# A change to a kernel

A Trainium2 kernel in Tile. Each change is traced through the code before it is run; then its result is given, and at the end why.

## The reference

~~~python
import numpy as np
import jax
import jax.numpy as jnp
def _softmax(x, axis=-1):
    return jax.nn.softmax(x, axis=axis)
def _gelu(x):
    return jax.nn.gelu(x, approximate=True)
def _silu(x):
    return jax.nn.silu(x)
def _sigmoid(x):
    return jax.nn.sigmoid(x)
def _layernorm(x, axis=-1, eps=1e-05):
    m = jnp.mean(x, axis=axis, keepdims=True)
    v = jnp.var(x, axis=axis, keepdims=True)
    return (x - m) / jnp.sqrt(v + eps)
def _scatter_add(tgt, idx, src, axis=0):
    return tgt.at[idx].add(src)
def _segment_sum(src, seg, n):
    return jax.ops.segment_sum(src, seg, n)
kernel_name = 'mk_gnn_resnorm_d2_gnn_r16_6e7d3a'
def setup_inputs(seed: int=0):
    np.random.seed(seed)
    _w = jnp.asarray
    def _rec_inputs():
        import jax
        import jax.numpy as jnp
        _gk = jax.random.key(seed)
        x = -0.0006008 + 1.001 * jax.random.normal(jax.random.fold_in(_gk, 1), (6250, 256), jnp.float32)
        src = jax.random.randint(jax.random.fold_in(_gk, 2), (100000,), 0, 6250, jnp.int32)
        dst = jnp.minimum((6250 * jax.random.uniform(jax.random.fold_in(_gk, 3), (100000,)) ** 2.0).astype(jnp.int32), 99999)
        _o = jnp.argsort(dst, stable=True)
        src = src[_o]
        dst = dst[_o]
        edge_attr_64 = -9.77346e-05 + 0.999888 * jax.random.normal(jax.random.fold_in(_gk, 12), (100000, 64), jnp.float32)
        return (x, src, dst, edge_attr_64)
    x, src, dst, edge_attr_64 = _rec_inputs()
    def _L0_gnn_setup():
        import jax, jax.numpy as jnp
        import numpy as np
        N_NODES = 625
        N_EDGES = 20000
        D = 256
        key = jax.random.key(seed)
        k1, k2, k3, k4, k5 = jax.random.split(key, 5)
        x = jax.random.normal(k1, (N_NODES, D), dtype=jnp.float32)
        src = jax.random.randint(k2, (N_EDGES,), 0, N_NODES, dtype=jnp.int32)
        dst = jax.random.randint(k3, (N_EDGES,), 0, N_NODES, dtype=jnp.int32)
        s = 1.0 / np.sqrt(D)
        theta_w = jax.random.uniform(k4, (D, D), jnp.float32, -s, s)
        theta_b = jnp.zeros((D,), jnp.float32)
        phi_w = jax.random.uniform(k5, (D, D), jnp.float32, -s, s)
        phi_b = jnp.zeros((D,), jnp.float32)
        return {'x': x, 'src': src, 'dst': dst, 'theta_w': theta_w, 'theta_b': theta_b, 'phi_w': phi_w, 'phi_b': phi_b}
    _L0_gnn_all = _L0_gnn_setup()
    _L0_gnn_in = {k: v for k, v in _L0_gnn_all.items() if k in ('theta_w', 'theta_b', 'phi_w', 'phi_b')}
    del _L0_gnn_all
    def _L1_gnn_setup():
        import jax, jax.numpy as jnp
        import numpy as np
        N_NODES = 3125
        N_EDGES = 50000
        FEAT = 256
        EDIM = 64
        OUT = 256
        key = jax.random.key(seed)
        ks = jax.random.split(key, 12)
        s_in = 1.0 / np.sqrt(FEAT)
        s_u = 1.0 / np.sqrt(OUT + EDIM)
        s_ro = 1.0 / np.sqrt(OUT)
        return {'x': jax.random.normal(ks[0], (N_NODES, FEAT), jnp.float32), 'he': jax.random.normal(ks[1], (N_EDGES, EDIM), jnp.float32), 'src': jax.random.randint(ks[2], (N_EDGES,), 0, N_NODES, jnp.int32), 'dst': jax.random.randint(ks[3], (N_EDGES,), 0, N_NODES, jnp.int32), 'W_in': jax.random.normal(ks[4], (FEAT, OUT), jnp.float32) * s_in, 'b_in': jnp.zeros((OUT,), jnp.float32), 'W_u0': jax.random.normal(ks[5], (OUT + EDIM, OUT), jnp.float32) * s_u, 'b_u0': jnp.zeros((OUT,), jnp.float32), 'W_u1': jax.random.normal(ks[6], (OUT + EDIM, OUT), jnp.float32) * s_u, 'b_u1': jnp.zeros((OUT,), jnp.float32), 'W_ro': jax.random.normal(ks[7], (OUT, OUT), jnp.float32) * s_ro, 'b_ro': jnp.zeros((OUT,), jnp.float32)}
    _L1_gnn_all = _L1_gnn_setup()
    _L1_gnn_in = {k: v for k, v in _L1_gnn_all.items() if k in ('W_in', 'b_in', 'W_u0', 'b_u0', 'W_u1', 'b_u1', 'W_ro', 'b_ro')}
    del _L1_gnn_all
    return {'x': x, 'src': src, 'dst': dst, 'edge_attr_64': edge_attr_64, 'L0_gnn_theta_w': _L0_gnn_in['theta_w'], 'L0_gnn_theta_b': _L0_gnn_in['theta_b'], 'L0_gnn_phi_w': _L0_gnn_in['phi_w'], 'L0_gnn_phi_b': _L0_gnn_in['phi_b'], 'L1_gnn_W_in': _L1_gnn_in['W_in'], 'L1_gnn_b_in': _L1_gnn_in['b_in'], 'L1_gnn_W_u0': _L1_gnn_in['W_u0'], 'L1_gnn_b_u0': _L1_gnn_in['b_u0'], 'L1_gnn_W_u1': _L1_gnn_in['W_u1'], 'L1_gnn_b_u1': _L1_gnn_in['b_u1'], 'L1_gnn_W_ro': _L1_gnn_in['W_ro'], 'L1_gnn_b_ro': _L1_gnn_in['b_ro']}
def reference(x, src, dst, edge_attr_64, L0_gnn_theta_w, L0_gnn_theta_b, L0_gnn_phi_w, L0_gnn_phi_b, L1_gnn_W_in, L1_gnn_b_in, L1_gnn_W_u0, L1_gnn_b_u0, L1_gnn_W_u1, L1_gnn_b_u1, L1_gnn_W_ro, L1_gnn_b_ro):
    import jax
    import jax.numpy as jnp
    def _L0_gnn_ref(x, src, dst, theta_w, theta_b, phi_w, phi_b):
        import jax, jax.numpy as jnp
        import numpy as np
        N_NODES = 625
        N_EDGES = 20000
        D = 256
        x_src = x[src]
        x_dst = x[dst]
        theta_x = (x_dst - x_src) @ theta_w.T + theta_b
        phi_x = x_src @ phi_w.T + phi_b
        e = jax.nn.relu(theta_x + phi_x)
        out = jax.ops.segment_max(e, dst, num_segments=x.shape[0])
        return jnp.where(jnp.isfinite(out), out, 0.0)
    def _L1_gnn_ref(x, he, src, dst, W_in, b_in, W_u0, b_u0, W_u1, b_u1, W_ro, b_ro):
        import jax, jax.numpy as jnp
        import numpy as np
        N_NODES = 3125
        N_EDGES = 50000
        FEAT = 256
        EDIM = 64
        OUT = 256
        n = x.shape[0]
        hv = x @ W_in + b_in
        deg = jax.ops.segment_sum(jnp.ones_like(dst, jnp.float32), dst, num_segments=n)
        has_in = (deg > 0)[:, None]
        for W, b in ((W_u0, b_u0), (W_u1, b_u1)):
            m = jnp.concatenate([hv[src], he], axis=-1)
            m = jax.nn.relu(m @ W + b)
            msg = jax.ops.segment_max(m, dst, num_segments=n)
            hv = jnp.where(has_in, msg + hv, hv)
        return jax.nn.relu(hv @ W_ro + b_ro)
    x = _layernorm(x + _L0_gnn_ref(x, src, dst, L0_gnn_theta_w, L0_gnn_theta_b, L0_gnn_phi_w, L0_gnn_phi_b), axis=-1)
    x = _layernorm(x + _L1_gnn_ref(x, edge_attr_64, src, dst, L1_gnn_W_in, L1_gnn_b_in, L1_gnn_W_u0, L1_gnn_b_u0, L1_gnn_W_u1, L1_gnn_b_u1, L1_gnn_W_ro, L1_gnn_b_ro), axis=-1)
    return x
_drawn_inputs = setup_inputs
def setup_inputs(seed=0):
    import zlib
    import numpy as np
    out = dict(_drawn_inputs(seed))
    spreads = {'L0_gnn_theta_b': (0.0, 0.1),
     'L0_gnn_phi_b': (0.0, 0.1),
     'L1_gnn_b_in': (0.0, 0.1),
     'L1_gnn_b_u0': (0.0, 0.1),
     'L1_gnn_b_u1': (0.0, 0.338),
     'L1_gnn_b_ro': (0.0, 0.315)}
    factors = {}
    for name, (base, spread) in spreads.items():
        noise = np.random.default_rng([zlib.crc32(name.encode()), seed]).standard_normal(out[name].shape)
        drawn = base * np.exp(spread * noise) if base else spread * noise
        out[name] = jnp.asarray(drawn.astype(out[name].dtype))
    for name, factor in factors.items():
        out[name] = (out[name] * factor).astype(out[name].dtype)
    return out
~~~

## The kernel

This version passes the check below. Parts that the changes do not touch are left out, as marked.

~~~python
from contextlib import ExitStack
import concourse.bass as bass
import concourse.tile as tile
from concourse import mybir
from concourse._compat import with_exitstack
from concourse.ap import dram_disjoint_views
F32 = mybir.dt.float32
BF16 = mybir.dt.bfloat16
I32 = mybir.dt.int32
AF = mybir.ActivationFunctionType
OP = mybir.AluOpType
AX = mybir.AxisListType
PSUM = bass.MemoryType.PSUM
DRAM = bass.MemoryType.DRAM
P = 128
N = 6250
D = 256
DE = 64
E = 100000
NT = 49
K = 8
GE = P * K
NG = -(-E // GE)
EP = NG * GE
STEPS = EP // P
W = DE + 2
# ... lines 27 to 40 stand in the diff
        return max(b for b in range(NB) if P * FIRST[b] <= max(p, 0))
    return near(P * t, -SLACK), near(P * (t + 1), SLACK)
SPAN = [span(t) for t in range(NT)]
@with_exitstack
def any_order(
    ctx: ExitStack, tc: tile.TileContext, x, xT, src, dst, he, th_wT, th_b, ph_wT, ph_b,
    w_in, b_in, w_u0, b_u0, w_u1, b_u1, w_ro, b_ro, out,
):
    nc = tc.nc
    const = ctx.enter_context(tc.tile_pool(name="any_const", bufs=1))
    dram = ctx.enter_context(tc.tile_pool(name="any_dram", bufs=1, space=DRAM))
    psum = ctx.enter_context(tc.tile_pool(name="any_psum", bufs=2, space=PSUM))
    jmp = const.tile([P, P], I32)
    nc.gpsimd.iota(jmp, pattern=[[1, P]], base=0, channel_multiplier=-1)
    ident = const.tile([P, P], F32)
    nc.vector.tensor_scalar(ident, jmp, 0.0, None, OP.is_equal)
    below = const.tile([P, P], F32)
    nc.vector.tensor_scalar(below, jmp, 0.0, None, OP.is_lt)
    above = const.tile([P, P], F32)
    nc.vector.tensor_scalar(above, jmp, 0.0, None, OP.is_gt)
    part_i = const.tile([P, 1], I32)
    nc.gpsimd.iota(part_i, pattern=[[0, 1]], base=0, channel_multiplier=1)
    part = const.tile([P, 1], F32)
    nc.vector.tensor_copy(part, part_i)
    col_i = const.tile([P, P], I32)
    nc.gpsimd.iota(col_i, pattern=[[1, P]], base=0, channel_multiplier=0)
    col = const.tile([P, P], BF16)
    nc.vector.tensor_copy(col, col_i)
    ones = const.tile([P, NT], F32)
    nc.vector.memset(ones, 1.0)
    eps = const.tile([P, 1], F32)
    nc.vector.memset(eps, EPS)
    low = const.tile([P, D], F32)
    nc.vector.memset(low, -BIG)
    rows = nc.dram_tensor("any_rows", [EP, W], F32, kind="Internal").ap()
    ways = dram_disjoint_views(rows, K)
    S = dram.tile([EP, D], F32, name="S_any")
    table = [dram.tile([N, D], F32, name=f"any_table{r}") for r in range(3)]
# ... lines 79 to 81 left out
    has = const.tile([P, NT], F32)
    end_i = const.tile([P, NT], I32)
    car_i = const.tile([P, NT], I32)
    lim = const.tile([P, STEPS], F32)
    lim2 = const.tile([P, P], F32)
    order = const.tile([P, STEPS, 2], I32)
    def height(t):
        return min(P, N - t * P)
    def broadcast(v, name):
        t = const.tile([P, D], F32, name=name)
        nc.scalar.dma_start(t, v.partition_broadcast(P))
        return t
    def weight(w, name):
        t = const.tile([P, 2, D], F32, name=name)
        nc.scalar.dma_start(t, w.rearrange("(k p) f -> p k f", p=P))
        return t
    tb = broadcast(th_b, "tb")
    pb = broadcast(ph_b, "pb")
    nc.vector.tensor_add(tb, tb, pb)
    bin_sb = broadcast(b_in, "bin_sb")
    bu = [broadcast(b_u0, "bu0"), broadcast(b_u1, "bu1")]
    bro = broadcast(b_ro, "bro")
    win_sb = weight(w_in, "win_sb")
    wu = [weight(w_u0[:D, :], "wu0"), weight(w_u1[:D, :], "wu1")]
    wro_sb = weight(w_ro, "wro_sb")
    thph = const.tile([P, 2, 2, D], F32)
# ... lines 108 to 111 left out
    for r, w in enumerate((w_u0, w_u1)):
        t = const.tile([P, 2, D], F32, name=f"whe{r}")
        nc.vector.memset(t, 0.0)
        for s in range(2):
            nc.scalar.dma_start(t[s * DE:(s + 1) * DE, s, :], w[D:, :])
        whe.append(t)
    with tc.tile_pool(name="any_sort1", bufs=1) as one, tc.tile_pool(name="any_sort", bufs=2) as pool:
        full = NG - 1
        rest = (E - full * GE) // K
        d_i = one.tile([P, NG, K], I32)
        s_i = one.tile([P, NG, K], I32)
        nc.vector.memset(d_i[:, full, :], PAD)
        nc.vector.memset(s_i[:, full, :], 0)
        for t, a in ((d_i, dst), (s_i, src)):
            nc.sync.dma_start(t[:, :full, :], a[:full * GE].rearrange("(g p j) -> p g j", p=P, j=K))
            nc.sync.dma_start(t[:rest, full, :], a[full * GE:].rearrange("(p j) -> p j", j=K))
        d_f = one.tile([P, NG * K], F32)
        nc.vector.tensor_copy(d_f, d_i.rearrange("p g j -> p (g j)"))
        bits = one.tile([P, NG * K], I32)
        lo = one.tile([P, NG * K], BF16)
        hi = one.tile([P, NG * K], BF16)
        nc.vector.tensor_scalar(bits, d_i.rearrange("p g j -> p (g j)"), P - 1, None, OP.bitwise_and)
        nc.vector.tensor_copy(lo, bits)
        nc.vector.tensor_scalar(bits, d_i.rearrange("p g j -> p (g j)"), 7, None, OP.arith_shift_right)
        nc.vector.tensor_copy(hi, bits)
        def one_hot(g):
            cut = slice(g * K, (g + 1) * K)
            ol = pool.tile([P, K, P], BF16, name="ol")
            nc.vector.tensor_tensor(ol, col.unsqueeze(1).to_broadcast([P, K, P]),
                                    lo[:, cut].unsqueeze(2).to_broadcast([P, K, P]), OP.is_equal)
            oh = pool.tile([P, K, NT], BF16, name="oh")
            nc.vector.tensor_tensor(oh, col[:, :NT].unsqueeze(1).to_broadcast([P, K, NT]),
                                    hi[:, cut].unsqueeze(2).to_broadcast([P, K, NT]), OP.is_equal)
            return ol, oh
        hist = psum.tile([P, 512], F32, tag="a", name="hist")
        for g in range(NG):
            ol, oh = one_hot(g)
            for j in range(K):
                nc.tensor.matmul(hist[:, :NT], ol[:, j, :], oh[:, j, :], start=(g == 0 and j == 0),
                                 stop=(g == NG - 1 and j == K - 1))
# ... lines 152 to 156 left out
        before = psum.tile([P, 512], F32, tag="a", name="before")
# ... lines 158 to 167 left out
        quot_i = one.tile([P, NT], I32)
        nc.vector.tensor_scalar(quot_i, end, 1.0 / STEPS, None, OP.mult)
# ... lines 170 to 173 left out
        nc.vector.scalar_tensor_tensor(over, owner, float(STEPS), end, OP.mult, OP.subtract)
        nc.vector.tensor_scalar(fix, over, 0.0, None, OP.is_gt)
        nc.vector.tensor_sub(owner, owner, fix)
        nc.vector.scalar_tensor_tensor(over, owner, float(STEPS), end, OP.mult, OP.subtract)
        nc.vector.tensor_scalar(fix, over, -float(STEPS), None, OP.is_le)
        nc.vector.tensor_add(owner, owner, fix)
        cross = one.tile([P, NT], F32)
        nc.vector.scalar_tensor_tensor(cross, owner, float(STEPS), start, OP.mult, OP.is_gt)
# ... lines 182 to 186 left out
        for g in range(NG):
            n = P if g < full else rest
            row = pool.tile([P, GE], I32, name="row")
            if g == full:
                nc.vector.memset(row, PAD)
            nc.sync.dma_start(row[:, :n * K], dst[g * GE:g * GE + n * K].partition_broadcast(P))
            line = pool.tile([P, K, W], F32, name="line", bufs=4)
            if g == full:
                nc.vector.memset(line[:, :, :DE], 0.0)
            nc.sync.dma_start(line[:n, :, :DE], he[g * GE:g * GE + n * K, :].rearrange("(p j) f -> p j f", j=K))
            line_i = line.bitcast(I32)
            nc.scalar.copy(line_i[:, :, DE], s_i[:, g, :])
            nc.scalar.copy(line_i[:, :, DE + 1], d_i[:, g, :])
            ol, oh = one_hot(g)
            row_lo = pool.tile([P, GE], I32, name="row_lo")
            nc.vector.tensor_scalar(row_lo, row, P - 1, None, OP.bitwise_and)
            olT = pool.tile([P, K, P], F32, name="olT")
            nc.vector.tensor_scalar(olT, row_lo.rearrange("p (q j) -> p j q", j=K), part, None, OP.is_equal)
            delta = psum.tile([P, 512], F32, tag="b", name="delta")
# ... lines 206 to 226 left out
            pos = pool.tile([P, K], I32, name="pos", bufs=4)
# ... lines 228 to 234 left out
        keep = one.tile([P, STEPS], F32)
# ... lines 236 to 242 left out
        nc.sync.dma_start(last[1:, :], rows_i.rearrange("(p s) w -> p s w", p=P)[:P - 1, STEPS - 1, DE + 1:])
        link = one.tile([P, 1], F32)
        nc.vector.tensor_tensor(link, last, order[:, 0, 1:2], OP.is_equal)
        nc.vector.tensor_mul(link, link, whole)
        nc.vector.tensor_scalar(link, link, 2.0 * BIG, -BIG, OP.mult, OP.add)
        link_p = psum.tile([P, 512], F32, tag="a", name="link_p")
        nc.tensor.transpose(link_p[:, :P], link.to_broadcast([P, P]), ident)
        nc.vector.tensor_copy(lim2, link_p[:, :P])
    node = ctx.enter_context(tc.tile_pool(name="any_node", bufs=1))
    x_sb = node.tile([P, NT, D], F32)
    h_sb = node.tile([P, NT, D], F32)
    early = ctx.enter_context(tc.tile_pool(name="any_early", bufs=1))
    for t in range(NT):
# ... lines 256 to 258 left out
        nc.scalar.dma_start(xt[:, :, :n], xT.rearrange("(k p) n -> p k n", p=P)[:, :, t * P:t * P + n])
        ps = psum.tile([P, 512], F32, tag="c", name="ps0", bufs=4)
        for k in range(2):
            nc.tensor.matmul(ps[:n, :], xt[:, k, :n], thph[:, k].rearrange("p a f -> p (a f)"),
                             start=(k == 0), stop=(k == 1))
        g0 = early.tile([P, D], F32, name="g", bufs=2)
        nc.scalar.copy(g0[:n], ps[:n, :D])
        nc.vector.tensor_add(h_sb[:n, t, :], ps[:n, D:], tb[:n])
        nc.scalar.dma_start(table[0][t * P:t * P + n, :], g0[:n])
    work = ctx.enter_context(tc.tile_pool(name="any_work", bufs=2))
    def edges(r):
        S_v = S.rearrange("(p s) f -> p s f", p=P)
        R_v = rows.rearrange("(p s) w -> p s w", p=P)
        prev = None
        for c in range(STEPS // K):
            run = work.tile([P, K, D], F32, name="run", bufs=2)
            for j in range(K):
                s = c * K + j
                nc.gpsimd.indirect_dma_start(
                    out=run[:, j, :], out_offset=None, in_=table[r],
                    in_offset=bass.IndirectOffsetOnAxis(ap=order[:, s, 0:1], axis=0))
            if r > 0:
                hr = work.tile([P, K, DE], F32, name="hr", bufs=3)
                nc.scalar.dma_start(hr, R_v[:, c * K:(c + 1) * K, :DE])
                hp = psum.tile([P, 512], F32, tag="a", name="hp")
                for q in range(K // 2):
                    nc.tensor.transpose(hp[:, q * P:(q + 1) * P], hr[:, 2 * q:2 * q + 2, :].rearrange("p s f -> p (s f)"), ident)
                hT = work.tile([P, K // 2, P], F32, name="hT")
                nc.scalar.copy(hT.rearrange("p q e -> p (q e)"), hp)
                for q in range(K // 2):
                    ps = psum.tile([P, 512], F32, tag="c", name="psh", bufs=4)
                    nc.tensor.matmul(ps, hT[:, q, :], whe[r - 1].rearrange("p s f -> p (s f)"),
                                     start=True, stop=True)
                    two = run[:, 2 * q:2 * q + 2, :].rearrange("p s f -> p (s f)")
                    nc.vector.tensor_add(two, two, ps)
            for j in range(K):
                s = c * K + j
                if s:
                    nc.vector.scalar_tensor_tensor(run[:, j, :], prev, lim[:, s:s + 1], run[:, j, :],
# ... lines 298 to 300 left out
        lp = psum.tile([P, 512], F32, tag="b", name="lp")
        for k in range(2):
            nc.tensor.transpose(lp[:, k * P:(k + 1) * P], prev[:, k * P:(k + 1) * P], ident)
        cT = work.tile([P, 2, P], F32, name="cT")
        for k in range(2):
            nc.vector.tensor_tensor_scan(cT[:, k, :], lim2, lp[:, k * P:(k + 1) * P], -BIG, OP.min, OP.max)
        cp = psum.tile([P, 512], F32, tag="b", name="cp")
        for k in range(2):
            nc.tensor.transpose(cp[:, k * P:(k + 1) * P], cT[:, k, :], ident)
        cs = work.tile([P, D], F32, name="cs")
        nc.vector.tensor_copy(cs, cp[:, :D])
        nc.sync.dma_start(carry[r][:P, :], cs)
    def best(r, t, n):
        m = work.tile([P, D], F32, name="m", bufs=3)
        nc.gpsimd.indirect_dma_start(out=m[:n], out_offset=None, in_=S,
                                     in_offset=bass.IndirectOffsetOnAxis(ap=end_i[:n, t:t + 1], axis=0))
        v = work.tile([P, D], F32, name="v", bufs=3)
# ... lines 318 to 321 left out
    def norm(dest, a, n):
        st = work.tile([P, nc.vector.BN_STATS_DIM], F32, name="st")
        nc.vector.bn_stats(st[:n], a)
        mv = work.tile([P, nc.vector.BN_AGGR_DIM], F32, name="mv")
        nc.vector.bn_aggr(mv[:n], st[:n])
        sd = work.tile([P, 1], F32, name="sd")
        nc.scalar.activation(sd[:n], mv[:n, 1:2], AF.Sqrt, bias=eps[:n])
        rs = work.tile([P, 1], F32, name="rs")
        nc.vector.reciprocal(rs[:n], sd[:n])
        nc.vector.tensor_scalar(dest, a, mv[:n, 0:1], rs[:n], OP.subtract, OP.mult)
    def project(a, n, w):
        tp = psum.tile([P, 512], F32, tag="b", name="tp")
        for k in range(2):
            nc.tensor.transpose(tp[:, k * P:k * P + n], a[:, k * P:(k + 1) * P], ident[:n, :n])
        aT = work.tile([P, 2, P], F32, name="aT", bufs=3)
        nc.scalar.copy(aT[:, :, :n], tp[:, :2 * P].rearrange("p (k e) -> p k e", k=2)[:, :, :n])
        ps = psum.tile([P, 512], F32, tag="c", name="psp", bufs=4)
        for k in range(2):
            nc.tensor.matmul(ps[:n, :D], aT[:, k, :n], w[:, k, :], start=(k == 0), stop=(k == 1))
        return ps[:n, :D]
    def to_table(r, t, n):
        ps = project(h_sb[:n, t, :], n, wu[r - 1])
        g1 = work.tile([P, D], F32, name="g", bufs=3)
        nc.vector.tensor_add(g1[:n], ps, bu[r - 1][:n])
        nc.scalar.dma_start(table[r][t * P:t * P + n, :], g1[:n])
    edges(0)
    for t in range(NT):
        n = height(t)
        m = best(0, t, n)
        nc.vector.tensor_add(m[:n], m[:n], h_sb[:n, t, :])
        nc.vector.tensor_scalar(m[:n], m[:n], 0.0, has[:n, t:t + 1], OP.max, OP.mult)
        nc.vector.tensor_add(m[:n], m[:n], x_sb[:n, t, :])
        norm(x_sb[:n, t, :], m[:n], n)
        ps = project(x_sb[:n, t, :], n, win_sb)
        nc.vector.tensor_add(h_sb[:n, t, :], ps, bin_sb[:n])
        to_table(1, t, n)
    for r in (1, 2):
        edges(r)
        for t in range(NT):
# ... lines 361 to 363 left out
            nc.vector.tensor_add(h_sb[:n, t, :], h_sb[:n, t, :], m[:n])
            if r == 1:
                to_table(2, t, n)
            else:
                ps = project(h_sb[:n, t, :], n, wro_sb)
                o = work.tile([P, D], F32, name="g", bufs=3)
                nc.vector.tensor_add(o[:n], ps, bro[:n])
                nc.vector.scalar_tensor_tensor(o[:n], o[:n], 0.0, x_sb[:n, t, :], OP.max, OP.add)
                y = work.tile([P, D], F32, name="y")
                norm(y[:n], o[:n], n)
                nc.sync.dma_start(out[t * P:t * P + n, :], y[:n])
@with_exitstack
def gnn_kernel(
    ctx: ExitStack, tc: tile.TileContext, x, xT, src, dst, he, th_wT, th_b, ph_wT, ph_b,
    w_in, b_in, w_u0, b_u0, w_u1, b_u1, w_ro, b_ro, pos, heT, xTn, xn, w_inT, out,
):
    nc = tc.nc
    const = ctx.enter_context(tc.tile_pool(name="const", bufs=1))
    dram = ctx.enter_context(tc.tile_pool(name="dram", bufs=1, space=DRAM))
    table = [dram.tile([ROWS, D], F32, name=f"table{r}") for r in range(3)]
    jmp = const.tile([P, P], I32)
    nc.gpsimd.iota(jmp, pattern=[[1, P]], base=0, channel_multiplier=-1)
    ident = const.tile([P, P], F32)
    nc.vector.tensor_scalar(ident, jmp, 0.0, None, OP.is_equal)
    above = const.tile([P, P], F32)
    nc.vector.tensor_scalar(above, jmp, 0.0, None, OP.is_gt)
    every = const.tile([P, P], F32)
    nc.vector.memset(every, 1.0)
    col_i = const.tile([P, P], I32)
    nc.gpsimd.iota(col_i, pattern=[[1, P]], base=0, channel_multiplier=0)
    col = const.tile([P, P], BF16)
    nc.vector.tensor_copy(col, col_i)
    col_f = const.tile([P, P], F32)
    nc.vector.tensor_copy(col_f, col_i)
    floor = const.tile([1, NB], F32)
    nc.vector.memset(floor, 0.0)
    ceil = const.tile([1, NB], F32)
    nc.vector.memset(ceil, float(PAD))
    for b in range(1, NB):
        done = [t for t in range(NT) if SPAN[t][1] < b]
        ahead = [t for t in range(NT) if SPAN[t][0] >= b]
        if done:
            nc.vector.memset(floor[:, b:b + 1], float(P * (done[-1] + 1)))
        if ahead:
# ... lines 408 to 439 stand in the diff
            out_of = pro.tile([1, 2, NB], F32, name="out_of", bufs=1)
            nc.vector.tensor_tensor(out_of[:, 0, :], fd[0:1, :], floor, OP.is_lt)
            nc.vector.tensor_tensor(out_of[:, 1, :], fd[0:1, :], ceil, OP.is_gt)
            bad = pro.tile([1, 1], F32, name="bad", bufs=1)
            nc.vector.tensor_reduce(bad, out_of.rearrange("p a b -> p (a b)"), AX.X, OP.max)
            nc.vector.tensor_max(downs[0:1, :], downs[0:1, :], bad)
# ... lines 446 to 452 stand in the diff
                "p (b s) -> p b s", s=BLOCKS[0]), AX.X, OP.min)
# ... lines 454 to 460 stand in the diff
            nc.vector.tensor_copy(hi, bits)
        turn = 0
        for g, xg in enumerate(parts):
            g0 = pro.tile([P, PART, D], F32, name="g0", bufs=3)
            for i in range(0, PART, 2):
                w = min(2, PART - i)
                ps = pps.tile([P, 512], F32, name="ps0")
                for q in range(w):
                    for k in range(2):
                        nc.tensor.matmul(ps[:, q * D:(q + 1) * D], xg[:, k, (i + q) * P:(i + q + 1) * P], wd[:, k, :],
                                         start=(k == 0), stop=(k == 1))
                put = g0[:, i:i + w, :].rearrange("p a f -> p (a f)")
                (nc.scalar.copy if turn % 2 else nc.vector.tensor_copy)(put, ps[:, :w * D])
                turn += 1
            nc.sync.dma_start(table[0][g * PART * P:(g + 1) * PART * P, :].rearrange("(a p) f -> p a f", p=P), g0)
# ... lines 476 to 478 left out
    with tc.If(bad > 0) as cmp:
        any_order(tc, x, xT, src, dst, he, th_wT, th_b, ph_wT, ph_b, w_in, b_in, w_u0, b_u0, w_u1, b_u1,
# ... lines 481 to 483 left out
@with_exitstack
def in_order(ctx: ExitStack, tc: tile.TileContext, g):
    nc = tc.nc
    table, ident, above, every, col, col_f = (g[n] for n in ("table", "ident", "above", "every", "col", "col_f"))
    whole, lim, lo, hi, s_s, fd, pd, ld, nd = (g[n] for n in ("whole", "lim", "lo", "hi", "s_s", "fd", "pd", "ld", "nd"))
    heT, xTn, xn, out = (g[n] for n in ("heT", "xTn", "xn", "out"))
    ctx.enter_context(tc.manual_schedule())
# ... lines 491 to 497 stand in the diff
    end_i = one.tile([P, NT], I32, name="end_i")
    eps = one.tile([P, 1], F32, name="eps")
    nc.vector.memset(eps, EPS)
    ones = one.tile([P, NT], F32, name="ones")
    nc.vector.memset(ones, 1.0)
    def weight(w, name):
        t = one.tile([P, 2, D], F32, name=name)
        nc.scalar.dma_start(t, w.rearrange("(k p) f -> p k f", p=P))
        return t
    def line(v, name):
        t = one.tile([1, D], F32, name=name)
        nc.scalar.dma_start(t, v.rearrange("(o f) -> o f", o=1))
        return t
    th = weight(g["th_wT"], "th")
    tb, pb = line(g["th_b"], "tb"), line(g["ph_b"], "pb")
    wcat = one.tile([P, 2, 2 * D], F32, name="wcat")
# ... lines 514 to 524 stand in the diff
    bro = line(g["b_ro"], "bro")
    whe = []
    for r, w in enumerate((g["w_u0"], g["w_u1"])):
        t = one.tile([P, 2, D], F32, name=f"whe{r}")
        nc.vector.memset(t, 0.0)
        for s in range(2):
            nc.scalar.dma_start(t[s * DE:(s + 1) * DE, s, :], w[D:, :])
        whe.append(t)
    link = one.tile([P, NB], F32, name="link")
# ... lines 534 to 537 left out
    nid = one.tile([P, NB], F32, name="nid")
    def lanes():
        goes = one.tile([P, NB], F32, name="goes")
        nc.vector.tensor_tensor(goes, ld, nd, OP.is_equal)
        nc.vector.tensor_mul(goes, goes, whole)
        nc.vector.tensor_scalar(goes, goes, -1.0, 1.0, OP.mult, OP.add)
        cross = one.tile([P, NB], F32, name="cross")
        nc.vector.tensor_tensor(cross, fd, pd, OP.is_equal)
        nc.vector.tensor_mul(goes, goes, cross)
        nc.vector.scalar_tensor_tensor(nid, fd, 1.0, goes, OP.add, OP.mult)
        nc.vector.tensor_scalar(nid, nid, -1.0, None, OP.add)
    def fuse(i):
        ps = psum.tile([P, 512], F32, tag="pr", name="fuse_p")
        for k in range(2):
# ... lines 552 to 574 stand in the diff
        nc.vector.tensor_copy(cnt, hist[:, :NT])
        ps = psum.tile([P, 512], F32, tag="pr", name="sums")
        nc.tensor.matmul(ps[:, :NT], above, cnt, start=True, stop=True)
        nc.tensor.matmul(ps[:, 64:64 + NT], every, cnt, start=True, stop=True)
        sums.append(ps)
        nc.vector.tensor_scalar(has, cnt, 0.0, None, OP.is_gt)
    def ends_b():
        lower, total = sums[0][:, :NT], sums[0][:, 64:64 + NT]
# ... lines 583 to 588 left out
    def stats(a, name):
        st = work.tile([P, nc.vector.BN_STATS_DIM], F32, name="st")
        nc.vector.bn_stats(st, a)
        mv = work.tile([P, nc.vector.BN_AGGR_DIM], F32, name="mv", bufs=4)
        nc.vector.bn_aggr(mv, st)
        sd = work.tile([P, 1], F32, name="sd", bufs=4)
        nc.scalar.activation(sd, mv[:, 1:2], AF.Sqrt, bias=eps)
        return mv, sd
    def norm(dest, a, mv, sd):
        nc.vector.reciprocal(sd, sd)
        nc.vector.tensor_scalar(dest, a, mv[:, 0:1], sd, OP.subtract, OP.mult)
    def turned(a):
        tp = psum.tile([P, 512], F32, tag="tp", name="tp")
        for k in range(2):
            nc.tensor.transpose(tp[:, k * P:(k + 1) * P], a[:, k * P:(k + 1) * P], ident)
        aT = work.tile([P, 2, P], F32, name="aT")
        nc.scalar.copy(aT.rearrange("p k e -> p (k e)"), tp[:, :2 * P])
        return aT
# ... lines 607 to 614 stand in the diff
        def at(slot, f, *a):
            tasks.setdefault(slot, []).append((f, a))
        S_w, S_r = S[r]
        carried_in = []
        pending = []
        def sources(s):
            if s % K == 0:
                runs[s // K] = work.tile([P, K, D], F32, name="run", bufs=4)
            nc.gpsimd.indirect_dma_start(
                out=runs[s // K][:, s % K, :], out_offset=None, in_=table[r],
                in_offset=bass.IndirectOffsetOnAxis(ap=s_s[:, s:s + 1], axis=0))
        def features(c):
            hT[c] = work.tile([P, K // 2, P], F32, name="hT", bufs=4)
            nc.scalar.dma_start(hT[c].rearrange("p q e -> p (q e)"), heT[c])
        def pair(i):
            c, q = divmod(i, K // 2)
            hp[i] = psum.tile([P, 512], F32, tag="he", name="hp")
# ... lines 632 to 634 left out
        def over_lanes(b, last):
            lp = psum.tile([P, 512], F32, tag="tp", name="lp")
            nc.tensor.transpose(lp[:, 2 * P:3 * P], link[:, b:b + 1].to_broadcast([P, P]), ident)
            lim2 = work.tile([P, P], F32, name="lim2")
            nc.scalar.copy(lim2, lp[:, 2 * P:3 * P])
            for k in range(2):
                nc.tensor.transpose(lp[:, k * P:(k + 1) * P], last[:, k * P:(k + 1) * P], ident)
            to, of = cT[b % 2], cT[(b + 1) % 2]
            def scan():
                for k in range(2):
                    nc.vector.tensor_tensor_scan(to[:, k, 1:], lim2, lp[:, k * P:(k + 1) * P],
                                                 of[:, k, P:] if b else 0.0, OP.min, OP.max)
                if b:
                    nc.scalar.copy(to[:, :, 0:1], of[:, :, P:])
                else:
                    nc.vector.memset(to[:, :, 0:1], 0.0)
            def back():
                cp = psum.tile([P, 512], F32, tag="tp", name="cp")
                for k in range(2):
                    nc.tensor.transpose(cp[:, k * P:(k + 1) * P], to[:, k, :P], ident)
                carried_in.append(b)
                nc.scalar.copy(cs[:, b % KEPT, :D], cp[:, :D])
            at(FIRST[b] + BLOCKS[b], scan)
            at(FIRST[b] + BLOCKS[b] + 1, back)
        def node(t, g, b):
# ... lines 660 to 662 left out
            def rows():
                o["m"] = work.tile([P, D], F32, name="m", bufs=7)
                i = nc.gpsimd.indirect_dma_start(
                    out=o["m"], out_offset=None, in_=S_r[:P * (FIRST[SPAN[t][1]] + BLOCKS[SPAN[t][1]]), :],
                    in_offset=bass.IndirectOffsetOnAxis(ap=end_i[:, t:t + 1], axis=0))
                for w in pending:
                    tc.add_manual_dep(i.ins, w.ins.name, mybir.DependencyInfo(
                        mybir.DependencyClass.Sync, mybir.DependencyReason.DATA), reason="rows of S")
                pending.clear()
            def picks():
                o["pick"] = []
                for blk in range(SPAN[t][0], SPAN[t][1] + 1):
                    p = work.tile([P, P], F32, name="pick", bufs=4)
                    nc.vector.tensor_scalar(p, col_f, nid[:, blk:blk + 1], float(-P * t), OP.subtract, OP.is_equal)
                    o["pick"].append((blk, p))
            def carried():
                assert max(carried_in) - SPAN[t][0] < KEPT
                o["v"] = psum.tile([P, 512], F32, tag="v", name="v")
# ... lines 681 to 697 stand in the diff
            def first_d():
                o["mv"] = stats(o["m"], "m")
            def first_e():
# ... lines 701 to 712 stand in the diff
            def next_b():
                nc.vector.tensor_add(h_sb[:, t, :], h_sb[:, t, :], o["m"])
                o["aT"] = turned(h_sb[:, t, :])
            def next_c():
                o["ps"] = times(o["aT"], wu1 if r == 1 else wro, bu1 if r == 1 else bro, D)
# ... lines 718 to 745 stand in the diff
            at(8, lanes)
            for i in range(2):
                at(10 + i, fuse, i)
            at(12, fuse_b)
            for i in range(NT // PART):
                at(14 + 8 * i, lambda i=i: nc.sync.dma_start(x_sb[:, i * PART:(i + 1) * PART, :],
                                                             xn[:, i * PART:(i + 1) * PART, :]))
            for c in range(NG):
                at(3 * c + 4, count, c)
            begin = 3 * NG + 6
            at(begin - 2, ends_a)
            at(begin - 1, ends_b)
        gap = (4, 4, 6)[r]
# ... lines 759 to 771 stand in the diff
            c, j = divmod(s, K)
            if r > 0:
                if s == 0:
                    for i in range(4):
                        features(i)
                    pair(0)
# ... lines 778 to 784 stand in the diff
            cur = runs[c][:, j, :]
# ... lines 786 to 795 stand in the diff
            for f, a in tasks.pop(s, ()):
                f(*a)
        while tasks:
            for f, a in tasks.pop(min(tasks)):
                f(*a)
    for r in range(3):
        sweep(r)
def kernel(x, src, dst, edge_attr_64, L0_gnn_theta_w, L0_gnn_theta_b, L0_gnn_phi_w, L0_gnn_phi_b,
           L1_gnn_W_in, L1_gnn_b_in, L1_gnn_W_u0, L1_gnn_b_u0, L1_gnn_W_u1, L1_gnn_b_u1,
           L1_gnn_W_ro, L1_gnn_b_ro):
    import numpy as np
    import concourse.bacc as bacc
# ... lines 808 to 814 stand in the diff
    d, p, s = laid(dst, PAD), laid(dst, PAD, -1), laid(src, 0)
    flat = np.concatenate([b.reshape(-1) for b in d])
    nxt = np.concatenate([flat[1:], np.full(1, -1, flat.dtype)])
    edge = [np.stack([b[:, 0] for b in d], 1), np.stack([b[:, 0] for b in p], 1), np.stack([b[:, -1] for b in d], 1),
# ... lines 819 to 825 stand in the diff
        ("theta_wT", np.asarray(L0_gnn_theta_w).T), ("theta_b", L0_gnn_theta_b),
        ("phi_wT", np.asarray(L0_gnn_phi_w).T), ("phi_b", L0_gnn_phi_b),
        ("W_in", L1_gnn_W_in), ("b_in", L1_gnn_b_in), ("W_u0", L1_gnn_W_u0), ("b_u0", L1_gnn_b_u0),
        ("W_u1", L1_gnn_W_u1), ("b_u1", L1_gnn_b_u1), ("W_ro", L1_gnn_W_ro), ("b_ro", L1_gnn_b_ro),
        ("pos", pos), ("heT", heT), ("xTn", xn.T.reshape(2, P, ROWS).transpose(1, 0, 2)),
        ("xn", xn.reshape(NT, P, D).transpose(1, 0, 2)), ("W_inT", np.asarray(L1_gnn_W_in).T),
    ]
    nc = bacc.Bacc("TRN2", target_bir_lowering=False, num_devices=1)
    arrays, args = {}, []
    for name, a in given:
        a = np.ascontiguousarray(a)
        arrays[f"in_{name}"] = a
        args.append(nc.dram_tensor(f"in_{name}", a.shape, mybir.dt.from_np(a.dtype), kind="ExternalInput").ap())
    args.append(nc.dram_tensor("out", (N, D), F32, kind="ExternalOutput").ap())
# ... lines 840 to 843 left out
~~~

## The check

Each version is built for the chip and then run in the instruction-level simulator with its race detector on. The run must end, and the outputs must be finite and agree with the reference within bounds. A version can fail by a data race, a semaphore race, a deadlock, NaN or inf, wrong values, a read of memory that it has not written, or a refusal by the build. The simulator fills memory that was never written with NaN and refuses most reads of bytes that still belong to an earlier tile. Tile gives a tile its slot at its first write; tiles of one tag take their slots in the order in which the code first writes them, while other ready work may be reordered; a deadlock over slots is found when the kernel is built.

## Change 1, to the kernel above

~~~diff
--- before.py
+++ after.py
@@ -27,14 +27,16 @@
 PAD = P * NT - 1
 BIG = 1.7e38
 EPS = 1e-5
-BLOCKS = [56] * 12 + [48, 32, 16, 16]
+BLOCKS = [56] * 12 + [48, 32, 16, 8, 6]
 NB = len(BLOCKS)
+FS = sum(BLOCKS)
+FE = P * FS
 FIRST = [sum(BLOCKS[:b]) for b in range(NB)]
 PART = 7
 ROWS = P * NT
 AHEAD = 2 * K
 KEPT = 7
-SLACK = 950
+SLACK = 600
 def span(t):
     def near(n, off):
         p = E * (min(n, N) / N) ** 0.5 + off
@@ -408,32 +410,32 @@
             nc.vector.memset(ceil[:, b:b + 1], float(P * ahead[0] - 1))
     ends_sb = const.tile([P, 4, NB], I32)
     fd, pd, ld, nd = (ends_sb[:, i, :] for i in range(4))
-    s_s = const.tile([P, STEPS], I32)
+    s_s = const.tile([P, FS], I32)
     whole = const.tile([P, NB], F32)
-    lim = const.tile([P, STEPS], F32)
+    lim = const.tile([P, FS], F32)
     breaks = const.tile([P, 1], I32)
-    lo = const.tile([P, STEPS], BF16)
-    hi = const.tile([P, STEPS], BF16)
+    lo = const.tile([P, FS], BF16)
+    hi = const.tile([P, FS], BF16)
     with tc.manual_schedule(), tc.tile_pool(name="pro", bufs=2) as pro, \
             tc.tile_pool(name="pro_ps", bufs=4, space=PSUM) as pps:
         wd = pro.tile([P, 2, D], F32, name="wd", bufs=1)
         wt = pro.tile([P, 2, D], F32, name="wt", bufs=1)
         nc.scalar.dma_start(wd, ph_wT.rearrange("(k p) f -> p k f", p=P))
         nc.scalar.dma_start(wt, th_wT.rearrange("(k p) f -> p k f", p=P))
-        dp = pro.tile([P, 2 * STEPS], I32, name="dp", bufs=1)
-        d_s, p_s = dp[:, :STEPS], dp[:, STEPS:]
+        dp = pro.tile([P, 2 * FS], I32, name="dp", bufs=1)
+        d_s, p_s = dp[:, :FS], dp[:, FS:]
         parts = []
         for g in range(NT // PART):
             xg = pro.tile([P, 2, PART * P], F32, name="xg", bufs=NT // PART)
             nc.sync.dma_start(xg, xTn[:, :, g * PART * P:(g + 1) * PART * P])
             parts.append(xg)
             if g == 0:
-                nc.sync.dma_start(dp, pos[:, 4 * NB:4 * NB + 2 * STEPS])
+                nc.sync.dma_start(dp, pos[:, 4 * NB:4 * NB + 2 * FS])
                 nc.sync.dma_start(ends_sb.rearrange("p a b -> p (a b)"), pos[:, :4 * NB])
-        nc.sync.dma_start(s_s, pos[:, 4 * NB + 2 * STEPS:])
+        nc.sync.dma_start(s_s, pos[:, 4 * NB + 2 * FS:])
         nc.vector.tensor_sub(wd, wd, wt)
         def check():
-            down = pro.tile([P, STEPS], F32, name="down", bufs=1)
+            down = pro.tile([P, FS], F32, name="down", bufs=1)
             nc.vector.tensor_tensor(down, p_s, d_s, OP.is_gt)
             downs = pro.tile([P, 1], F32, name="downs", bufs=1)
             nc.vector.tensor_reduce(downs, down, AX.X, OP.max)
@@ -446,7 +448,7 @@
             breaks_p = pps.tile([P, 512], F32, name="breaks_p", bufs=1)
             nc.tensor.matmul(breaks_p[:, :1], every, downs, start=True, stop=True)
             nc.vector.tensor_copy(breaks, breaks_p[:, :1])
-            keep = pro.tile([P, STEPS], F32, name="down", bufs=1)
+            keep = pro.tile([P, FS], F32, name="down", bufs=1)
             nc.vector.tensor_tensor(keep, p_s, d_s, OP.is_equal)
             alike = BLOCKS.count(BLOCKS[0])
             nc.vector.tensor_reduce(whole[:, :alike], keep[:, :alike * BLOCKS[0]].rearrange(
@@ -454,7 +456,7 @@
             for b in range(alike, NB):
                 nc.vector.tensor_reduce(whole[:, b:b + 1], keep[:, FIRST[b]:FIRST[b] + BLOCKS[b]], AX.X, OP.min)
             nc.vector.tensor_scalar(lim, keep, 2.0 * BIG, -BIG, OP.mult, OP.add)
-            bits = pro.tile([P, STEPS], I32, name="bits", bufs=1)
+            bits = pro.tile([P, FS], I32, name="bits", bufs=1)
             nc.vector.tensor_scalar(bits, d_s, P - 1, None, OP.bitwise_and)
             nc.vector.tensor_copy(lo, bits)
             nc.vector.tensor_scalar(bits, d_s, 7, None, OP.arith_shift_right)
@@ -491,7 +493,7 @@
     one = ctx.enter_context(tc.tile_pool(name="one", bufs=1))
     work = ctx.enter_context(tc.tile_pool(name="work", bufs=2))
     psum = ctx.enter_context(tc.tile_pool(name="psum", bufs=2, space=PSUM))
-    S = [dram_disjoint_views(nc.dram_tensor(f"S{r}", [EP, D], F32, kind="Internal").ap(), 2) for r in range(3)]
+    S = [dram_disjoint_views(nc.dram_tensor(f"S{r}", [FE, D], F32, kind="Internal").ap(), 2) for r in range(3)]
     x_sb = one.tile([P, NT, D], F32, name="x_sb")
     h_sb = one.tile([P, NT, D], F32, name="h_sb")
     has = one.tile([P, NT], F32, name="has")
@@ -514,11 +516,9 @@
     nc.scalar.dma_start(wcat[:, :, :D], g["w_in"].rearrange("(k p) f -> p k f", p=P))
     winT = weight(g["w_inT"], "winT")
     wu0 = weight(g["w_u0"][:D, :], "wu0")
-    bcat = one.tile([1, 2 * D], F32, name="bcat")
-    nc.scalar.dma_start(bcat[:, :D], g["b_in"].rearrange("(o f) -> o f", o=1))
     binT = one.tile([P, 2], F32, name="binT")
     nc.scalar.dma_start(binT, g["b_in"].rearrange("(k p) -> p k", p=P))
-    bu0 = line(g["b_u0"], "bu0")
+    b2 = line(g["b_u0"], "b2")
     wu1 = weight(g["w_u1"][:D, :], "wu1")
     bu1 = line(g["b_u1"], "bu1")
     wro = weight(g["w_ro"], "wro")
@@ -552,23 +552,25 @@
             nc.tensor.matmul(ps[:, :D], winT[:, k, i * P:(i + 1) * P], wu0[:, k, :], start=(k == 0), stop=(k == 1))
         nc.scalar.copy(wcat[:, i, D:], ps[:, :D])
     def fuse_b():
-        ps = psum.tile([P, 512], F32, tag="pr", name="fuse_p")
-        for k in range(2):
-            nc.tensor.matmul(ps[:1, :D], binT[:, k:k + 1], wu0[:, k, :], start=(k == 0), stop=(k == 1))
-        nc.vector.tensor_add(bcat[:, D:], ps[:1, :D], bu0)
+        for b, w in ((b2, wu0), (bu1, wu1), (bro, wro)):
+            ps = psum.tile([P, 512], F32, tag="pr", name="fuse_p")
+            for k in range(2):
+                nc.tensor.matmul(ps[:1, :D], binT[:, k:k + 1], w[:, k, :], start=(k == 0), stop=(k == 1))
+            nc.vector.tensor_add(b, b, ps[:1, :D])
         nc.vector.tensor_add(tb, tb, pb)
     hist = psum.tile([P, 512], F32, tag="v", name="hist")
     def count(c):
-        cut = slice(c * K, (c + 1) * K)
+        k = min(K, FS - c * K)
+        cut = slice(c * K, c * K + k)
         ol = work.tile([P, K, P], BF16, name="ol", bufs=1)
-        nc.vector.tensor_tensor(ol, col.unsqueeze(1).to_broadcast([P, K, P]),
-                                lo[:, cut].unsqueeze(2).to_broadcast([P, K, P]), OP.is_equal)
+        nc.vector.tensor_tensor(ol[:, :k, :], col.unsqueeze(1).to_broadcast([P, k, P]),
+                                lo[:, cut].unsqueeze(2).to_broadcast([P, k, P]), OP.is_equal)
         oh = work.tile([P, K, NT], BF16, name="oh", bufs=1)
-        nc.vector.tensor_tensor(oh, col[:, :NT].unsqueeze(1).to_broadcast([P, K, NT]),
-                                hi[:, cut].unsqueeze(2).to_broadcast([P, K, NT]), OP.is_equal)
-        for j in range(K):
+        nc.vector.tensor_tensor(oh[:, :k, :], col[:, :NT].unsqueeze(1).to_broadcast([P, k, NT]),
+                                hi[:, cut].unsqueeze(2).to_broadcast([P, k, NT]), OP.is_equal)
+        for j in range(k):
             nc.tensor.matmul(hist[:, :NT], ol[:, j, :], oh[:, j, :], start=(c == 0 and j == 0),
-                             stop=(c == NG - 1 and j == K - 1))
+                             stop=(c == NG - 1 and j == k - 1))
     cnt, incl, end = (one.tile([P, NT], F32, name=n) for n in ("cnt", "incl", "end"))
     sums = []
     def ends_a():
@@ -607,8 +609,9 @@
     def times(aT, w, b, n, tag="pr"):
         ps = psum.tile([P, 512], F32, tag=tag, name="prod")
         for k in range(2):
-            nc.tensor.matmul(ps[:, :n], aT[:, k, :], w[:, k, :], start=(k == 0), stop=False)
-        nc.tensor.matmul(ps[:, :n], every[0:1, :], b, start=False, stop=True)
+            nc.tensor.matmul(ps[:, :n], aT[:, k, :], w[:, k, :], start=(k == 0), stop=(k == 1 and b is None))
+        if b is not None:
+            nc.tensor.matmul(ps[:, :n], every[0:1, :], b, start=False, stop=True)
         return ps
     def sweep(r):
         tasks = {}
@@ -681,17 +684,19 @@
                 for blk, p in o["pick"]:
                     nc.tensor.matmul(o["v"][:, :N1], p, cs[:, blk % KEPT, :N1], start=(blk == SPAN[t][0]),
                                      stop=(blk == SPAN[t][1]))
-                if r == 0:
-                    o["h"] = times(o["xT"], th, tb, D, tag="he")
             def x_in():
                 o["xT"] = work.tile([P, 2, P], F32, name="xT", bufs=3)
                 nc.sync.dma_start(o["xT"], xTn[:, :, t * P:(t + 1) * P])
+            def theta():
+                o["h"] = times(o["xT"], th, tb, D, tag="he")
+            def theta_out():
+                nc.scalar.copy(h_sb[:, t, :], o["h"][:, :D])
             def first_a():
                 no = work.tile([P, 1], F32, name="no")
                 nc.vector.tensor_scalar(no, o["v"][:, D:D + 1], -1.0, BIG, OP.add, OP.mult)
                 nc.vector.scalar_tensor_tensor(o["m"], o["v"][:, :D], no, o["m"], OP.add, OP.max)
             def first_b():
-                nc.vector.tensor_add(o["m"], o["m"], o["h"][:, :D])
+                nc.vector.tensor_add(o["m"], o["m"], h_sb[:, t, :])
                 nc.scalar.activation(o["m"], o["m"], AF.Relu, scale=has[:, t:t + 1])
             def first_c():
                 nc.vector.tensor_add(o["m"], o["m"], x_sb[:, t, :])
@@ -701,12 +706,15 @@
                 norm(x_sb[:, t, :], o["m"], *o["mv"])
                 o["aT"] = turned(x_sb[:, t, :])
             def first_f():
-                o["ps"] = times(o["aT"], wcat, bcat, 2 * D)
+                o["g"] = times(o["aT"], wcat[:, :, D:], b2, D)
             def first_g():
+                o["ps"] = times(o["aT"], wcat[:, :, :D], None, D)
+            def first_h():
                 new = work.tile([P, D], F32, name="new", bufs=3)
-                nc.scalar.copy(new, o["ps"][:, D:])
+                nc.scalar.copy(new, o["g"][:, :D])
+                nc.scalar.dma_start(table[1][t * P:(t + 1) * P, :], new)
+            def first_i():
                 nc.scalar.copy(h_sb[:, t, :], o["ps"][:, :D])
-                nc.sync.dma_start(table[1][t * P:(t + 1) * P, :], new)
             def next_a():
                 nc.vector.tensor_max(o["m"], o["m"], o["v"][:, :D])
                 nc.scalar.activation(o["m"], o["m"], AF.Relu, scale=has[:, t:t + 1])
@@ -718,28 +726,31 @@
             def next_d():
                 new = work.tile([P, D], F32, name="new", bufs=3)
                 nc.scalar.copy(new, o["ps"][:, :D])
-                nc.sync.dma_start(table[2][t * P:(t + 1) * P, :], new)
+                nc.scalar.dma_start(table[2][t * P:(t + 1) * P, :], new)
             def last_d():
                 nc.vector.scalar_tensor_tensor(o["m"], o["ps"][:, :D], 0.0, x_sb[:, t, :], OP.max, OP.add)
             def last_e():
                 o["mv"] = stats(o["m"], "m")
             def last_f():
-                y = work.tile([P, D], F32, name="new", bufs=3)
-                norm(y, o["m"], *o["mv"])
-                nc.sync.dma_start(out[t * P:t * P + n, :], y[:n])
+                o["y"] = work.tile([P, D], F32, name="new", bufs=3)
+                norm(o["y"], o["m"], *o["mv"])
+            def last_g():
+                nc.scalar.dma_start(out[t * P:t * P + n, :], o["y"][:n])
             at(g, rows)
             if r == 0:
-                at(b - 12, x_in)
+                at(8 * t + 8, x_in)
+                at(8 * t + 20, theta)
+                at(8 * t + 21, theta_out)
             at(b - 3, picks)
             at(b - 2, carried)
             if r == 0:
                 for i, f in ((0, first_a), (1, first_b), (3, first_c), (4, first_d), (6, first_e), (7, first_f),
-                             (9, first_g)):
+                             (8, first_g), (9, first_h), (10, first_i)):
                     at(b + i, f)
             else:
                 for i, f in ((0, next_a), (2, next_b), (3, next_c)):
                     at(b + i, f)
-                for i, f in ((5, next_d),) if r == 1 else ((5, last_d), (6, last_e), (8, last_f)):
+                for i, f in ((5, next_d),) if r == 1 else ((5, last_d), (6, last_e), (8, last_f), (9, last_g)):
                     at(b + i, f)
         begin = 0
         if r == 0:
@@ -759,13 +770,13 @@
         b = 0
         for t in range(NT):
             e = max(FIRST[SPAN[t][1]] + BLOCKS[SPAN[t][1]], begin)
-            b = max(b + (gap if b < STEPS else 3), e + 4, min(e + AHEAD + 4, STEPS + 4))
+            b = max(b + (gap if b < FS else 3), e + 4, min(e + AHEAD + 4, FS + 4))
             node(t, max(e, b - AHEAD - 4), b)
         runs, hT, hp = {}, {}, {}
         prev = None
         blk = 0
-        for s in range(-AHEAD, STEPS):
-            if s + AHEAD < STEPS:
+        for s in range(-AHEAD, FS):
+            if s + AHEAD < FS:
                 sources(s + AHEAD)
             if s < 0:
                 continue
@@ -778,7 +789,7 @@
                 elif j == 0 and c + 3 < NG:
                     features(c + 3)
                 if s % 2 == 0:
-                    if s + 2 < STEPS:
+                    if s + 2 < FS:
                         pair(s // 2 + 1)
                     two = runs[c][:, j:j + 2, :].rearrange("p s f -> p (s f)")
                     nc.vector.tensor_add(two, two, hp.pop(s // 2))
@@ -786,10 +797,11 @@
             if s > FIRST[blk]:
                 nc.vector.scalar_tensor_tensor(cur, prev, lim[:, s:s + 1], cur, OP.min, OP.max)
             prev = cur
-            if j == K - 1:
-                size = BLOCKS[blk]
-                to = S_w[P * FIRST[blk]:P * (FIRST[blk] + size), :].rearrange("(p s) f -> p s f", p=P)
-                pending.append(nc.sync.dma_start(to[:, s - FIRST[blk] - j:s - FIRST[blk] + 1, :], runs.pop(c)))
+            if j == K - 1 or s >= FS - 4 and s % 2:
+                k = 2 if s > FS - 4 else j + 1
+                to = S_w[P * FIRST[blk]:P * (FIRST[blk] + BLOCKS[blk]), :].rearrange("(p s) f -> p s f", p=P)
+                at_ = s + 1 - k - FIRST[blk]
+                pending.append(nc.sync.dma_start(to[:, at_:at_ + k, :], runs[c][:, j + 1 - k:j + 1, :]))
             if s == FIRST[blk] + BLOCKS[blk] - 1:
                 over_lanes(blk, prev)
                 blk += 1
@@ -808,7 +820,7 @@
     from concourse.bass_utils import run_bass_kernel_spmd
     def laid(a, pad, first=None):
         a = np.asarray(a)
-        a = np.concatenate([a, np.full((EP - E,) + a.shape[1:], pad, a.dtype)])
+        a = np.concatenate([a, np.full((FE - E,) + a.shape[1:], pad, a.dtype)])
         if first is not None:
             a = np.concatenate([np.full(1, first, a.dtype), a[:-1]])
         return [a[P * f:P * (f + n)].reshape((P, n) + a.shape[1:]) for f, n in zip(FIRST, BLOCKS)]
@@ -819,7 +831,8 @@
             np.stack([nxt[P * f:P * (f + n)].reshape(P, n)[:, -1] for f, n in zip(FIRST, BLOCKS)], 1)]
     pos = np.concatenate(edge + [np.concatenate(a, 1) for a in (d, p, s)], 1).astype(np.int32)
     heT = np.concatenate(laid(edge_attr_64, 0), 1)
-    heT = heT.reshape(P, STEPS // K, K // 2, 2 * DE).transpose(1, 3, 2, 0).reshape(STEPS // K, P, K // 2 * P)
+    heT = np.pad(heT, ((0, 0), (0, NG * K - FS), (0, 0)))
+    heT = heT.reshape(P, NG, K // 2, 2 * DE).transpose(1, 3, 2, 0).reshape(NG, P, K // 2 * P)
     xn = np.concatenate([np.asarray(x), np.zeros((ROWS - N, D), np.float32)])
     given = [
         ("x", x), ("xT", np.asarray(x).T), ("src", src), ("dst", dst), ("he", edge_attr_64),
~~~

### Trace

1. The diff, hunk by hunk.
 - Constants: BLOCKS ends 48, 32, 16, 8, 6; FS and FE are new; SLACK is 600.
 - Prologue: s_s, lim, lo, hi, down, keep and bits become FS wide, dp 2 * FS wide; the `pos` slices follow.
 - S: [FE, D] instead of [EP, D].
 - Biases: bcat goes; b2 is new; fuse_b changes b2, bu1 and bro.
 - count: a partial last chunk.
 - times: the bias may be None.
 - Node tasks: theta and theta_out (tag "he", h_sb), first_f to first_i (tag "pr"), table and out stores on the scalar queue, last_g.
 - Sweep: loop bounds FS; the store of runs into S has a new condition and width.
 - Host: laid pads to FE; heT is padded to NG*K steps.

2. Sizes. 12*56 = 672, and 672+48+32+16+8+6 = 782 = FS. FE = 128*782 = 100096, which covers E = 100000. NB = 17, and FIRST ends 672, 720, 752, 768, 776. NG = 98, and NG*K = 784 = FS + 2. `pos` is 4*17 + 3*782 wide, so `pos[:, 4 * NB + 2 * FS:]` has exactly 782 columns for s_s.

3. heT: is the reshape whole? (128, 782, 64) is padded to (128, 784, 64), and 784*64 = 98*4*128. The result is (98, P, 512), and `features(c)` reads heT[c] for c up to 97. `pair` is issued for s+2 < 782, so the last index is 390, inside chunk 97. That closes.

4. count. For c = 97, k = min(8, 782-776) = 6. The slice is 776:782, the masks are `ol[:, :6, :]`, and the matmuls run over j = 0..5 with stop at j == k-1 = 5. The unwritten tail of ol and oh is not read by a matmul.

5. Algebra of the biases. h_sb now holds x@W_in without b_in. b2 becomes b_u0 + b_in@W_u0, bu1 gains b_in@W_u1, and bro gains b_in@W_ro. Each message adds to h, so the missing b_in is carried once into every later projection, which these sums restore. In times with b None, stop falls on k == 1. fuse_b runs in slot 12 and theta first in slot 20, after tb has pb added.

6. theta and h_sb. For t = 0, x_in is in slot 8, theta in 20 and theta_out in 21. For t = 1 they are 16, 28, 29; for t = 48 they are 392, 404, 405. xT has three buffers and at most two are live. First use is first_b at b+1. begin = 3*98+6 = 300, so b for t = 0 is at least 320, later than 21; b for t = 48 is past 782. `first_i` writes h_sb[t] at b+10, after first_b. Order holds. The second operand of first_b is now SBUF, which is legal.

7. Tag "pr", two buffers. g is made at b+7 and read at b+9; ps is made at b+8 and read at b+10. With the closest spacing of 3, the next g is at b+10 and the next ps at b+11. Each comes after the read of the slot it takes.

8. KEPT = 7 against 17 blocks. In sweep 2 (gap 6), tiles t = 35..39 have e = 720, giving b = 740, 746, 752, 758, 764; then 772, 778, 784, and 787 for t = 43. `back` of block 16 runs at 783, and t = 43 has its carried at 785 with SPAN[43][0] = 13 (step about 728). 16 - 13 = 3. In sweep 0, tile 0 has carried at 318, when block 4 is the last carried in. The assert holds at both ends.

9. SLACK 600. Positions deviate by at most about 158 for one sigma, so 600 is wide, and the floor/ceil test sends other inputs to any_order. The in-order path is expected.

10. The store into S. The question is whether every step is stored once.
`if j == K - 1 or s >= FS - 4 and s % 2:` and `k = 2 if s > FS - 4 else j + 1`, with FS - 4 = 778.
 - s = 7: j = 7, k = 8, at_ = 0; columns 0:8 of block 0.
 - s = 399: block 7 (FIRST 392), j = 7, k = 8, at_ = 0.
 - s = 775: block 15 (FIRST 768), k = 8, at_ = 0, steps 768..775.
 - s = 776: even, no store. s = 777: j = 1, odd, but 777 >= 778 is false, so no store. s = 778: even.
 - s = 779: j = 3, 779 > 778 so k = 2, at_ = 779+1-2-776 = 2; runs[97][:, 2:4] goes to columns 2:4.
 - s = 781: j = 5, k = 2, at_ = 4; columns 4:6.
Columns 0:2 of block 16, steps 776 and 777, are stored by no instruction. The loop ends at 781, so j == 7 never occurs in chunk 97 to pick them up.

11. Do those rows get read? Block 16 starts at S row 128*776 = 99328, with row 99328 + 6p + s' for column s'. Unwritten are all rows with s' in {0, 1}, a third of the block. Real edges in it run from 99328 to 99999, 672 of them. Near the top of the dst range a node has about 100000/(2*6250) = 8 edges, so about 84 nodes end in this block and roughly 28 end on an unwritten row. `rows` gathers S_r by `end_i[:, t:t + 1]`; its computation is left out, but it picks the row of a node's last edge in edge order, the order in which laid places edges. Tiles 47 and 48 have span end 16 and limit `P * (776 + 6)`, so those rows are within reach. The pending dependencies only order writes that exist.

12. Could another writer fill them? S[r] is a fresh Internal DRAM tensor per sweep, and its only printed writer is this store. No memset exists. The carried-in path supplies values from earlier lanes, not the gathered row. So sweep 0 already gathers never-written DRAM into m, and first_a takes it as in1 of a max.

13. Remaining places. Moving table and out stores to the scalar queue changes only the issuing engine; the tile dependencies on table[r] are still made. last_g reads o["y"] one slot after last_f, with three "new" buffers. SBUF growth is small.

14. Weighing. Shapes, schedule slots and bias algebra hold. The missing store of steps 776 and 777 is certain on every schedule, and is met in sweep 0 when the last node tiles gather their end rows. The bytes were never written, so the forecast is a read of unwritten memory; the same event could be reported as NaN, which ranks second.

Verdict before the run: it reads memory that it has not written, or goes out of bounds (chance of passing: 4 in 100).

### Result

The version produced NaN or inf.

~~~text
NonfiniteError: S0 has 7680 nan elements, 23.4375% of the runs that the gather moves
~~~

## Trying a fix

Step 10 found it: steps 776 and 777 of S0 are never stored. The message's 7680 elements are 30 rows of 256, or 23.4375% of one 128-row gather. The repair widens the store at s = 779 to four columns, which adds no DMA.

~~~diff
--- before.py
+++ after.py
@@ -799,5 +799,5 @@
             prev = cur
             if j == K - 1 or s >= FS - 4 and s % 2:
-                k = 2 if s > FS - 4 else j + 1
+                k = 2 if s > FS - 3 else j + 1
                 to = S_w[P * FIRST[blk]:P * (FIRST[blk] + BLOCKS[blk]), :].rearrange("(p s) f -> p s f", p=P)
                 at_ = s + 1 - k - FIRST[blk]
~~~

At s = 779 the test 779 > 779 is false, so k = 4 and at_ = 0; at s = 781 k = 2 and at_ = 4. Block 16 is then stored whole and once, in all three sweeps, and full chunks keep k = 8. The store stays ahead of the gathers from slot 782 and is in pending. No tile or count changes. The risk is a second fault in the late slots or the new theta path that the NaN hid. Chance of passing: 88 in 100.

The patched version passed the check.

The pass confirms that storing columns 0:4 at s = 779 and 4:6 at s = 781 removes the NaN, and the run showed no second fault; the patched version was not run on a chip. This cures the fault: the missing rows are now written. No part of the change is given up, and the printed code shows no other place to mend. The other hunks passed only together, so none is proven alone.

## Why change 1 failed

The rule comes from the check's text: memory never written is NaN, so each row of S that a gather can index needs a store first. Before the change all entries of BLOCKS were multiples of K = 8, so `j == K - 1` closed each block. The last block of 6 steps ends at j = 5 and lost that cover; the added stores at s = 779 and s = 781, each two columns wide, cover only its last four steps. By the code a chip is harmed too: the gather would bring whatever the DRAM held into the max (not run).

The trace in hindsight. The forecast was right about the event: unwritten rows of S reach the gather in sweep 0. The message names it by its NaN, which the trace ranked second as a report of the same event. Step 10 decided it by running s = 775 to 781; steps 11 and 12 tied it to the gather and to the lack of another writer. The result settles the doubt whether `end_i` reaches those rows, which step 11 took from left-out lines.

To carry over. When the last chunk of a loop becomes partial and its stores are split, list each store's step and column range for that chunk and check that together they cover every column a later gather can index.
